# A change to a kernel

A Trainium2 kernel in Tile for eight cores. Each change is traced through the code before it is run; then its result is given, and at the end why.

## The inputs

From the reference program:

~~~python
kernel_name = 'mk_cond_seq_d2_seqx_r4_6b415d'
~~~

The reference program's inputs, by name, type and shape, before any split over the cores:

~~~text
x: bfloat16 [32, 64, 256]
cond_256: bfloat16 [32, 64]
L0_cond_norm_w: bfloat16 [256, 64]
L0_cond_up_w: bfloat16 [2048, 256]
L0_cond_down_w: bfloat16 [256, 1024]
L1_cond_Wd: bfloat16 [128, 256]
L1_cond_bd: bfloat16 [128]
L1_cond_Wu: bfloat16 [256, 128]
L1_cond_bu: bfloat16 [256]
L1_cond_Wdd: bfloat16 [32768, 64]
L1_cond_bdd: bfloat16 [32768]
L1_cond_Wdu: bfloat16 [32768, 64]
L1_cond_bdu: bfloat16 [32768]
~~~

## The kernel

This version passes the check below.

~~~python
from concourse import mybir, bass
BF = mybir.dt.bfloat16
F16 = mybir.dt.float16
F32 = mybir.dt.float32
AF = mybir.ActivationFunctionType
ALU = mybir.AluOpType
AX = mybir.AxisListType
CORES = ("core_a", "core_b", "hbm")
def input_shard_spec():
    return {
        "x": (CORES, None, None),
        "L0_cond_up_w": (CORES, None),
        "L0_cond_down_w": (None, CORES),
        "L1_cond_Wdd": (CORES, None),
        "L1_cond_bdd": (CORES,),
        "L1_cond_Wdu": (CORES, None),
        "L1_cond_bdu": (CORES,),
        "L1_cond_Wd": (CORES, None),
        "L1_cond_Wu": (CORES, None),
    }
def kernel(tc, ins, outs):
    nc = tc.nc
    with tc.sbuf_pool(name="sb", bufs=1) as sb, tc.psum_pool(name="ps", bufs=8) as ps:
        with tc.manual_schedule():
            body(tc, nc, ins, outs[0], sb, ps)
def body(tc, nc, ins, out, sb, ps):
    V, S, G, T = nc.vector, nc.scalar, nc.gpsimd, nc.tensor
    groups = [list(range(8))]
    def tile(shape, dt, name):
        return sb.tile(shape, dt, name=name)
    zz = tile([128, 512], BF, "zz")
    def bank(dt=F32, fill=0, n=512):
        b = ps.tile([128, 512], F32, name="bk")
        for _ in range(fill):
            T.matmul(b[:, 0:n], zz[:, 0:128], zz[:, 0:n], start=True, stop=True)
        return b[:] if dt is F32 else b[:].bitcast(dt)
    xn = tile([128, 2, 256], BF, "xn")
    dnat = tile([128, 2, 128], BF, "dnat")
    upn = tile([128, 2, 256], BF, "upn")
    wdn = tile([128, 32, 64], BF, "wdn")
    wun = tile([128, 8, 4, 64], BF, "wun")
    bwd = tile([32, 256], BF, "bwd")
    bwu = tile([64, 128], BF, "bwu")
    bdn = tile([128, 1], BF, "bdn")
    bub = tile([128, 256], BF, "bub")
    cn = tile([32, 64], BF, "cn")
    nwn = tile([128, 2, 64], BF, "nwn")
    ld = nc.sync.dma_start
    ld(out=upn[:], in_=ins["L0_cond_up_w"].rearrange("(k p) d -> p k d", p=128))
    ld(out=nwn[:], in_=ins["L0_cond_norm_w"].rearrange("(p c) h -> p c h", c=2))
    ld(out=cn[:], in_=ins["cond_256"][:, :])
    ld(out=xn[:], in_=ins["x"].rearrange("b s d -> (b s) d").rearrange("(t p) d -> p t d", p=128))
    ld(out=dnat[:], in_=ins["L0_cond_down_w"].rearrange("(p c) f -> p c f", c=2))
    wdl = ins["L1_cond_Wdd"].rearrange("(p t) h -> p t h", p=128)
    ld(out=wdn[:, 0:16], in_=wdl[:, 0:16])
    V.memset(zz[:], 0.0)
    ident = tile([128, 128], BF, "ident")
    G.memset(ident[:], 0.0)
    G.affine_select(out=ident[:], in_=ident[:], pattern=[[-1, 128]], compare_op=ALU.not_equal,
                    fill=1.0, base=0, channel_multiplier=1)
    mhalf = tile([128, 2], F32, "mhalf")
    V.memset(mhalf[:], -0.5)
    gw = tile([128, 1], F32, "gw")
    S.activation(gw[:], mhalf[:, 0:1], AF.Gelu)
    cblk = tile([128, 64], BF, "cblk")
    V.memset(cblk[:], 0.0)
    ones = tile([128, 128], F32, "ones")
    V.memset(ones[:], 1.0)
    mag = tile([128, 2], F32, "mag")
    V.memset(mag[:, 0:1], -1536.0)
    V.memset(mag[:, 1:2], 1536.0)
    identp = tile([128, 128], BF, "identp")
    V.tensor_copy(identp[:].rearrange("p (e n) -> p e n", e=8), ident[:].rearrange("p (n e) -> p e n", e=8))
    identh = tile([128, 128], F16, "identh")
    V.tensor_copy(identh[:], ident[:])
    ident10 = tile([128, 128], BF, "ident10")
    V.tensor_scalar(ident10[:], ident[:], 10.0, None, op0=ALU.mult)
    identf = tile([128, 128], F32, "identf")
    V.tensor_copy(identf[:], ident[:])
    pid = V.partition_id()
    upT = tile([128, 2, 8, 2, 128], BF, "upT")
    rsum_all = tile([128, 8, 1], F32, "rsum_all")
    tT = tile([128, 8, 256], BF, "tT")
    wdT = tile([128, 8, 32, 4], BF, "wdT")
    wuT = tile([128, 8, 32, 4], BF, "wuT")
    every = tile([128, 2, 8, 256], BF, "every")
    with tc.collective(replica_groups=groups, sems=8,
                       shared_outs=[upT[:], rsum_all[:], tT[:], wdT[:], wuT[:], every[:]]) as cc:
        s_u0, s_u1, s_rs, s_t, s_wd, s_wu, s_o0, s_o1 = cc.sems
        upm = tile([128, 2, 2, 128], BF, "upm")
        def up_send(k):
            sem = (s_u0, s_u1)[k]
            inc = cc.remote_dma_broadcast_einops(
                upT[:, k].rearrange("p r c f -> p r (c f)"), upm[:, k].rearrange("p c f -> p (c f)"),
                remote_sem=sem, repeat="R p f -> S p R f")
            cc.wait_inc(sem, inc, acquire=[upT[:, k]])
        for k in range(2):
            ptu = bank(BF, fill=(9, 0)[k], n=256)
            for c in range(2):
                T.transpose(ptu[:, c * 128:(c + 1) * 128], upn[:, k, c * 128:(c + 1) * 128], ident[:])
            (V.tensor_copy, S.copy)[k](upm[:, k].rearrange("p c f -> p (c f)"), ptu[:, 0:256])
        up_send(0)
        G.memset(wdn[0:1, 16, 0:2], 0.0)
        ld(out=wdn[:, 16:32], in_=wdl[:, 16:32])
        ld(out=bwd[0:16, :], in_=ins["L1_cond_Wd"][:, :])
        ld(out=bwd[16:32, :], in_=ins["L1_cond_bdd"].rearrange("(n d) -> n d", d=256))
        ld(out=bwu[0:32, :], in_=ins["L1_cond_Wu"][:, :])
        ld(out=bwu[32:64, :], in_=ins["L1_cond_bdu"].rearrange("(d n) -> d n", n=128))
        ptc = bank(BF)
        for c in range(2):
            T.transpose(ptc[0:64, 128 + c * 128:256 + c * 128], nwn[:, c, :], ident[:])
        for g in range(2):
            T.transpose(ptc[g * 64:(g + 1) * 64, 0:32], cn[:], ident[0:32, 0:32])
        nwT = tile([64, 256], BF, "nwT")
        V.tensor_copy(nwT[:].rearrange("h (p c) -> h c p", c=2),
                      ptc[0:64, 128:384].rearrange("h (c p) -> h c p", c=2))
        V.tensor_copy(cblk[0:64, 0:32], ptc[0:64, 0:32])
        ptx = bank(BF, fill=1)
        for t in range(2):
            for c in range(2):
                T.transpose(ptx[:, (t * 2 + c) * 128:(t * 2 + c + 1) * 128], xn[:, t, c * 128:(c + 1) * 128],
                            ident[:])
        pscale = bank()
        for c in range(2):
            T.matmul(pscale[:, c * 32:c * 32 + 32], nwT[:, c * 128:(c + 1) * 128], cblk[0:64, 0:32],
                     start=True, stop=True)
        rsum = tile([128, 1], F32, "rsum")
        V.tensor_reduce(rsum[:], dnat[:], axis=AX.XY, op=ALU.add, apply_absolute_value=True)
        inc = cc.remote_dma_broadcast_einops(rsum_all[:], rsum[:], remote_sem=s_rs, repeat="R p f -> S p R f")
        cc.wait_inc(s_rs, inc, acquire=[rsum_all[:]])
        ms = tile([128, 2], F32, "ms")
        sq = tile([128, 256], BF, "sq")
        for t in range(2):
            S.activation(sq[:], xn[:, t, :], AF.Square, accum_out=ms[:, t:t + 1])
        up_send(1)
        G.memset(wun[:, 0, 0, 0:2], 0.0)
        wuv = ins["L1_cond_Wdu"].rearrange("(d4 dl n ni) h -> d4 n dl (ni h)", d4=4, dl=8, ni=4)
        for d4 in range(4):
            ld(out=wun[d4 * 32:(d4 + 1) * 32].rearrange("p dl ni h -> p dl (ni h)"), in_=wuv[d4])
        ld(out=bdn[:], in_=ins["L1_cond_bd"][:].unsqueeze(1))
        ld(out=bub[:], in_=ins["L1_cond_bu"][:].unsqueeze(0).broadcast_to([128, 256]))
        mse = tile([128, 2], F32, "mse")
        G.tensor_scalar(mse[:], ms[:], 1.0 / 256.0, 1e-6, op0=ALU.mult, op1=ALU.add)
        rs = tile([128, 2], F32, "rs")
        G.tensor_tensor(rs[:], mse[:], mhalf[:], op=ALU.pow)
        st = {}
        h = tile([128, 2, 1024], BF, "h")
        am2 = tile([128, 2, 2], F32, "am2")
        flo = tile([128, 2], F32, "flo")
        G.tensor_tensor(flo[:], mse[:], rs[:], op=ALU.mult)
        G.tensor_scalar(flo[:], flo[:], 1e-5 / 127.0, 0.0, op0=ALU.mult, op1=ALU.add)
        scaleT = tile([128, 2, 4], F32, "scaleT")
        V.tensor_scalar(scaleT[:], pscale[:, 0:64].rearrange("p (c b) -> p c b", c=2)[:, :, bass.ds(pid * 4, 4)],
                        1.0, None, op0=ALU.add)
        xsT = tile([128, 2, 2, 128], BF, "xsT")
        for t in range(2):
            V.tensor_tensor(
                xsT[:, t].rearrange("p c (b s) -> p c b s", b=2),
                ptx[:, t * 256:(t + 1) * 256].rearrange("p (c b s) -> p c b s", c=2, b=2),
                scaleT[:, :, 2 * t:2 * t + 2].unsqueeze(3).broadcast_to([128, 2, 2, 64]), op=ALU.mult)
        xp = tile([128, 2, 256], BF, "xp")
        V.tensor_copy(cblk[64:128, 32:64], ptc[64:128, 0:32])
        def permute_x(t):
            G.tensor_copy(xp[:, t].rearrange("p (g j e) -> p g j e", g=2, j=16),
                          xn[:, t].rearrange("p (e j g) -> p g j e", e=8, j=16))
        xTp = tile([128, 2, 2, 128], BF, "xTp")
        xb = tile([128, 2, 256], BF, "xb")
        def xp_transpose():
            st["pxp"] = pxp = bank(BF)
            for t in range(2):
                for g in range(2):
                    T.transpose(pxp[:, (t * 2 + g) * 128:(t * 2 + g + 1) * 128], xp[:, t, g * 128:(g + 1) * 128],
                                ident[:])
        def xp_evac():
            S.copy(xTp[:].rearrange("p t g k -> p (t g k)"), st["pxp"][:, 0:512])
        bdf = tile([128, 1], F32, "bdf")
        bwp = tile([32, 256], BF, "bwp")
        g_ = tile([128, 2, 2, 512], BF, "g_")
        pgs, pvs = {}, {}
        def up_mm(gate, t, k, fill=0):
            p = bank(fill=fill)
            (pgs if gate else pvs)[t, k] = p
            for c in range(2):
                T.matmul(p.rearrange("p (r f) -> p r f", r=4), xsT[:, t, c, :],
                         upT[:, k, gate * 4:gate * 4 + 4, c, :], start=(c == 0), stop=(c == 1))
        def gelu(t, a):
            S.activation(g_[:, t, a, :], pgs[t, a], AF.Gelu, scale=rs[:, t:t + 1])
        def val_copy(t, a):
            v = tile([128, 512], BF, "v%d%d" % (t, a))
            S.copy(v[:], pvs[t, a])
            pvs[t, a] = v[:]
        def mul(t, a, eng=V):
            eng.tensor_tensor(h[:, t, a * 512:(a + 1) * 512], pvs[t, a], g_[:, t, a, :], op=ALU.mult)
        def red(t, a):
            V.tensor_reduce(am2[:, t, a:a + 1], h[:, t, a * 512:(a + 1) * 512], axis=AX.X, op=ALU.max,
                            apply_absolute_value=True)
        wm = tile([128, 1], F32, "wm")
        rsw = tile([128, 2], F32, "rsw")
        tmine = tile([128, 256], BF, "tmine")
        tclip = tile([128, 2, 128], F32, "tclip")
        tern = tile([128, 2, 128], F16, "tern")
        def weight_sum():
            st["rtot"] = rtot = tile([128, 1], F32, "rtot")
            V.tensor_reduce(rtot[:], rsum_all[:], axis=AX.XY, op=ALU.add)
        def weight_mean():
            pm = bank()
            T.matmul(pm[:, 0:1], ones[:], st["rtot"][:], start=True, stop=True)
            V.tensor_scalar(wm[:], pm[:, 0:1], 1.0 / (256.0 * 1024.0), 1e-5, op0=ALU.mult, op1=ALU.max)
            st["ws"] = ws = tile([128, 1], F32, "ws")
            V.reciprocal(ws[:], wm[:])
            G.tensor_scalar(rsw[:], rs[:], wm[:, 0:1], 0.0, op0=ALU.mult, op1=ALU.add)
        def ternary(step):
            if step == 0:
                V.tensor_scalar(tclip[:], dnat[:], st["ws"][:, 0:1], 1.0, op0=ALU.mult, op1=ALU.min)
            else:
                V.tensor_scalar(tern[:], tclip[:], -1.0, 1536.0, op0=ALU.max, op1=ALU.add)
        def tern_transpose():
            ptt = bank(F16)
            for c in range(2):
                T.transpose(ptt[:, c * 128:(c + 1) * 128], tern[:, c, :], identh[:])
            S.activation(tmine[:].rearrange("p (g j e) -> p g j e", g=2, j=16),
                         ptt[:, 0:256].rearrange("p (g e j) -> p g j e", g=2, e=8), AF.Identity, bias=mag[:, 0:1])
            inc = cc.remote_dma_broadcast_einops(tT[:], tmine[:], remote_sem=s_t, repeat="R p f -> S p R f")
            cc.wait_inc(s_t, inc, acquire=[tT[:]])
        wdnT = tile([128, 2048], BF, "wdnT")
        wunT = tile([128, 16, 32, 4], BF, "wunT")
        wdS = tile([128, 8, 32, 4], BF, "wdS")
        wuS = tile([128, 8, 32, 4], BF, "wuS")
        wdv = wdnT[:].rearrange("p (m n) -> p n m", n=16)
        bdT = tile([128, 16, 2], BF, "bdT")
        buT = tile([128, 32], BF, "buT")
        def base_transpose():
            pb = bank(BF)
            for g in range(2):
                T.transpose(pb[:, g * 32:(g + 1) * 32], bwp[:, g * 128:(g + 1) * 128], ident[0:32, 0:32])
            T.transpose(pb[:, 64:128], bwu[:], ident[0:64, 0:64])
            st["pb"] = pb
        def base_scale():
            pbs = tile([128, 128], BF, "pbs")
            S.copy(pbs[:], st["pb"][:, 0:128])
            b2 = pbs[:, 0:64].rearrange("p (g k n) -> p k n g", g=2, k=2)
            for o, w, d in ((bdT[:], b2[:, 0], b2[:, 1]), (buT[:], pbs[:, 64:96], pbs[:, 96:128])):
                t10 = tile([128, 32], F32, "t10")
                t10v = t10[:] if len(w.shape) == 2 else t10[:].rearrange("p (n g) -> p n g", g=2)
                G.tensor_scalar(t10v, w, 10.0, 0.0, op0=ALU.mult, op1=ALU.add)
                G.tensor_tensor(o, t10v, d, op=ALU.add)
        def wd_transpose(half, fill=0):
            st["wd", half] = pt1 = bank(BF, fill=fill, n=256)
            for k in range(8):
                j = half * 8 + k
                T.transpose(pt1[:, k * 128:(k + 1) * 128], wdn[:, 2 * j:2 * j + 2, :].rearrange("p t h -> p (t h)"),
                            identp[:])
        def wd_evac(half, eng):
            eng(wdnT[:, half * 1024:(half + 1) * 1024], st["wd", half])
        def wd_mm(nh):
            ph = bank()
            for k in range(8):
                T.matmul(ph[:, k * 64:(k + 1) * 64], wdv[:, nh * 8 + k, :], cblk[:], start=True, stop=True)
            part = wdS[:, :, nh * 16:(nh + 1) * 16, :]
            S.copy(part, ph.rearrange("p (k s b) -> p s k b", s=8, b=4))
            base = bdT[:].rearrange("p n g -> p (n g)")[:, nh * 16:(nh + 1) * 16]
            G.tensor_tensor(part, part, base.unsqueeze(1).unsqueeze(3).broadcast_to([128, 8, 16, 4]), op=ALU.add)
        def wd_send():
            inc = cc.remote_dma_broadcast_einops(
                wdT[:].rearrange("p r k b -> p r (k b)"), wdS[:].rearrange("p s k b -> p s (k b)"),
                remote_sem=s_wd, rearrange="R P S F -> S P R F")
            cc.wait_inc(s_wd, inc, acquire=[wdT[:]])
        def wu_transpose(dlh, eng):
            pt1 = bank(BF)
            for g in range(2):
                for ni in range(4):
                    T.transpose(pt1[g * 64:(g + 1) * 64, ni * 128:(ni + 1) * 128], wun[:, 2 * dlh + g, ni, :], ident[:])
            eng(wunT[:, dlh * 4:dlh * 4 + 4].rearrange("p d n i -> p i d n"),
                pt1[:, 0:512].rearrange("p (i d n) -> p i d n", i=4, d=4))
        def wu_mm(dh):
            ph = bank()
            for k in range(8):
                d4, dlh = dh * 2 + k // 4, k % 4
                T.matmul(ph[:, k * 64:(k + 1) * 64], wunT[:, dlh * 4 + d4].rearrange("p n i -> p (n i)"), cblk[:],
                         start=True, stop=True)
            st["pwu", dh] = ph
        def wu_evac(dh):
            ph = st["pwu", dh]
            base = buT[:, dh * 16:(dh + 1) * 16]
            V.tensor_tensor(wuS[:, :, dh * 16:(dh + 1) * 16, :], ph.rearrange("p (d s b) -> p s d b", s=8, b=4),
                            base.unsqueeze(1).unsqueeze(3).broadcast_to([128, 8, 16, 4]), op=ALU.add)
        def wu_send():
            inc = cc.remote_dma_broadcast_einops(
                wuT[:].rearrange("p r d b -> p r (d b)"), wuS[:].rearrange("p s d b -> p s (d b)"),
                remote_sem=s_wu, rearrange="R P S F -> S P R F")
            cc.wait_inc(s_wu, inc, acquire=[wuT[:]])
        mine = tile([128, 2, 256], BF, "mine")
        wdTv = wdT[:].rearrange("p r (n g) b -> p g b (r n)", g=2)
        wuTv = wuT[:].rearrange("p r d b -> p b (r d)")
        qT = tile([128, 2, 8, 128], BF, "qT")
        def floor(t):
            pre = tile([128, 1], F32, "pre%d" % t)
            V.scalar_tensor_tensor(out=pre[:], in0=am2[:, t, 0:1], scalar=1.0 / 127.0, in1=flo[:, t:t + 1],
                                   op0=ALU.mult, op1=ALU.max)
            st["pre", t] = pre
        def scales(t):
            amc = tile([128, 1], F32, "amc%d" % t)
            V.tensor_scalar(amc[:], am2[:, t, 1:2], 1.0 / 127.0, st["pre", t][:, 0:1], op0=ALU.mult, op1=ALU.max)
            qs = tile([128, 1], F32, "qs%d" % t)
            V.reciprocal(qs[:], amc[:])
            st["qs", t], st["amc", t] = qs, amc
        def quant(t, eng=V):
            st["q", t] = q = tile([128, 1024], F16, "q%d" % t)
            eng.tensor_scalar(q[:], h[:, t], st["qs", t][:, 0:1], 1536.0, op0=ALU.mult, op1=ALU.add)
        def q_transpose(t, engs=(0, 0), fill=0):
            for k in range(2):
                ptq = bank(F16, fill=fill if k == 0 else 0)
                for c in range(4):
                    T.transpose(ptq[:, c * 128:(c + 1) * 128],
                                st["q", t][:, k * 512 + c * 128:k * 512 + (c + 1) * 128], identh[:])
                o = qT[:, t, k * 4:k * 4 + 4].rearrange("p c k -> p (c k)")
                if engs[k]:
                    S.activation(o, ptq[:, 0:512], AF.Identity, bias=mag[:, 0:1])
                else:
                    V.tensor_scalar(o, ptq[:, 0:512], -1536.0, None, op0=ALU.add)
        def ys_row(t):
            dg = tile([128, 128], F32, "dg%d" % t)
            G.tensor_scalar(dg[:], identf[:], st["amc", t][:, 0:1], rsw[:, t:t + 1], op0=ALU.mult, op1=ALU.mult)
            st["dg", t] = dg
        def ys_spread(t):
            dg = st["dg", t]
            pr = bank()
            T.matmul(pr[:, 0:128], ones[:], dg[:], start=True, stop=True)
            st["ysr", t] = r = tile([128, 128], F32, "ysr%d" % t)
            S.copy(r[:], pr[:, 0:128])
        def down(t, gs=(0, 1)):
            if gs[0] == 0:
                st["py", t] = bank()
            py = st["py", t]
            for g in gs:
                for c in range(8):
                    T.matmul(py[:, g * 128:(g + 1) * 128], tT[:, c % 4 * 2 + c // 4, g * 128:(g + 1) * 128],
                             qT[:, t, c, :], start=(c == 0), stop=(c == 7))
        def down_scale(t):
            st["z", t] = z = tile([128, 2, 128], BF, "z%d" % t)
            V.tensor_tensor(z[:], st["py", t][:, 0:256].rearrange("p (g k) -> p g k", g=2),
                            st["ysr", t][:].unsqueeze(1).broadcast_to([128, 2, 128]), op=ALU.mult)
        def ad_down(t, part):
            if part == 0:
                st["pd", t] = bank()
            pd, r = st["pd", t], (xTp[:, t] if part == 0 else st["z", t][:])
            for b in range(2):
                for g in range(2):
                    T.matmul(pd[:, b * 64:(b + 1) * 64], wdTv[:, g, 2 * t + b, :], r[:, g, b * 64:(b + 1) * 64],
                             start=(part == 0 and b == 0 and g == 0), stop=(part == 1 and b == 1 and g == 1))
        def ad_relu(t):
            dnT = tile([128, 128], BF, "dnT%d" % t)
            S.activation(dnT[:], st["pd", t][:, 0:128], AF.Relu, bias=bdf[:, 0:1], scale=0.1)
            st["dnT", t] = dnT
        def residual(t):
            st["pu", t] = pu = bank()
            puv = pu[:, 0:256].rearrange("p (e j g) -> p g j e", e=8, j=16)
            for g in range(2):
                T.matmul(puv[:, g], st["z", t][:, g, :], ident10[:], start=(g == 0), stop=False)
        def ad_up(t):
            pu = st["pu", t]
            for b in range(2):
                T.matmul(pu[b * 64:(b + 1) * 64, 0:256], st["dnT", t][:, b * 64:(b + 1) * 64],
                         wuTv[:, 2 * t + b, :], start=False, stop=True)
            V.scalar_tensor_tensor(out=mine[:, t, :], in0=pu[:, 0:256], scalar=0.1, in1=xb[:, t, :],
                                   op0=ALU.mult, op1=ALU.add)
        def send(t):
            sem = (s_o0, s_o1)[t]
            inc = cc.remote_dma_broadcast_einops(every[:, t], mine[:, t, :], remote_sem=sem, repeat="R p f -> S p R f")
            cc.wait_inc(sem, inc, acquire=[every[:, t]])
        permute_x(0)
        permute_x(1)
        wd_transpose(0, fill=1)
        wd_evac(0, V.tensor_copy)
        up_mm(1, 0, 0)
        gelu(0, 0)
        up_mm(0, 0, 0)
        up_mm(1, 1, 0)
        gelu(1, 0)
        weight_sum()
        mul(0, 0)
        weight_mean()
        G.tensor_copy(bwp[:].rearrange("n (g j e) -> n g j e", g=2, j=16),
                      bwd[:].rearrange("n (e j g) -> n g j e", e=8, j=16))
        up_mm(0, 1, 0)
        val_copy(1, 0)
        ternary(0)
        red(0, 0)
        ternary(1)
        mul(1, 0, G)
        wd_transpose(1)
        up_mm(1, 0, 1)
        gelu(0, 1)
        wd_evac(1, S.copy)
        up_mm(0, 0, 1)
        up_mm(1, 1, 1)
        gelu(1, 1)
        base_transpose()
        tern_transpose()
        xp_transpose()
        base_scale()
        G.tensor_copy(bdf[:], bdn[:])
        up_mm(0, 1, 1)
        floor(0)
        mul(0, 1)
        red(0, 1)
        red(1, 0)
        scales(0)
        floor(1)
        quant(0, G)
        mul(1, 1)
        red(1, 1)
        scales(1)
        quant(1)
        wd_mm(0)
        wd_mm(1)
        wd_send()
        for k in range(4):
            wu_transpose(k, S.copy)
        q_transpose(0, (0, 0))
        ys_row(0)
        ys_row(1)
        G.tensor_tensor(xb[:], xn[:], bub[:].unsqueeze(1).broadcast_to([128, 2, 256]), op=ALU.add)
        q_transpose(1, (1, 1))
        wu_mm(0)
        wu_mm(1)
        wu_evac(0)
        wu_evac(1)
        wu_send()
        ys_spread(0)
        xp_evac()
        down(0)
        ys_spread(1)
        down_scale(0)
        ad_down(0, 0)
        ad_down(1, 0)
        down(1, (0,))
        ad_down(0, 1)
        ad_relu(0)
        residual(0)
        down(1, (1,))
        down_scale(1)
        ad_up(0)
        send(0)
        ad_down(1, 1)
        ad_relu(1)
        residual(1)
        ad_up(1)
        send(1)
        ov = out.rearrange("b s d -> (b s) d").rearrange("(r t p) d -> t p r d", p=128, t=2)
        for t in range(2):
            nc.sync.dma_start(out=ov[t], in_=every[:, t])
~~~

## The check

Each version is built for the chip and then run in the instruction-level simulator with its race detector on. The run must end, and the outputs must be finite and agree with the reference within bounds. A version can fail by a data race, a semaphore race, a deadlock, NaN or inf, wrong values, a read of memory that it has not written, or a refusal by the build. The simulator fills memory that was never written with NaN and refuses most reads of bytes that still belong to an earlier tile. Tile gives a tile its slot at its first write; tiles of one tag take their slots in the order in which the code first writes them, while other ready work may be reordered; a deadlock over slots is found when the kernel is built.

## Change 1, to the kernel above

~~~diff
--- before.py
+++ after.py
@@ -173,6 +173,8 @@
                                 ident[:])
         def xp_evac():
             S.copy(xTp[:].rearrange("p t g k -> p (t g k)"), st["pxp"][:, 0:512])
+        seld = tile([32, 16], BF, "seld")
+        selu = tile([64, 32], BF, "selu")
         bdf = tile([128, 1], F32, "bdf")
         bwp = tile([32, 256], BF, "bwp")
         g_ = tile([128, 2, 2, 512], BF, "g_")
@@ -191,8 +193,8 @@
             pvs[t, a] = v[:]
         def mul(t, a, eng=V):
             eng.tensor_tensor(h[:, t, a * 512:(a + 1) * 512], pvs[t, a], g_[:, t, a, :], op=ALU.mult)
-        def red(t, a):
-            V.tensor_reduce(am2[:, t, a:a + 1], h[:, t, a * 512:(a + 1) * 512], axis=AX.X, op=ALU.max,
+        def red(t, a, eng=V):
+            eng.tensor_reduce(am2[:, t, a:a + 1], h[:, t, a * 512:(a + 1) * 512], axis=AX.X, op=ALU.max,
                             apply_absolute_value=True)
         wm = tile([128, 1], F32, "wm")
         rsw = tile([128, 2], F32, "rsw")
@@ -227,23 +229,14 @@
         wdS = tile([128, 8, 32, 4], BF, "wdS")
         wuS = tile([128, 8, 32, 4], BF, "wuS")
         wdv = wdnT[:].rearrange("p (m n) -> p n m", n=16)
-        bdT = tile([128, 16, 2], BF, "bdT")
-        buT = tile([128, 32], BF, "buT")
-        def base_transpose():
-            pb = bank(BF)
+        bduT = tile([128, 64], BF, "bduT")
+        def base_mm():
+            pb = bank()
+            o = pb[:, 0:32].rearrange("p (n g) -> p g n", g=2)
             for g in range(2):
-                T.transpose(pb[:, g * 32:(g + 1) * 32], bwp[:, g * 128:(g + 1) * 128], ident[0:32, 0:32])
-            T.transpose(pb[:, 64:128], bwu[:], ident[0:64, 0:64])
-            st["pb"] = pb
-        def base_scale():
-            pbs = tile([128, 128], BF, "pbs")
-            S.copy(pbs[:], st["pb"][:, 0:128])
-            b2 = pbs[:, 0:64].rearrange("p (g k n) -> p k n g", g=2, k=2)
-            for o, w, d in ((bdT[:], b2[:, 0], b2[:, 1]), (buT[:], pbs[:, 64:96], pbs[:, 96:128])):
-                t10 = tile([128, 32], F32, "t10")
-                t10v = t10[:] if len(w.shape) == 2 else t10[:].rearrange("p (n g) -> p n g", g=2)
-                G.tensor_scalar(t10v, w, 10.0, 0.0, op0=ALU.mult, op1=ALU.add)
-                G.tensor_tensor(o, t10v, d, op=ALU.add)
+                T.matmul(o[:, g], bwp[:, g * 128:(g + 1) * 128], seld[:], start=True, stop=True)
+            T.matmul(pb[:, 32:64], bwu[:], selu[:], start=True, stop=True)
+            S.copy(bduT[:], pb[:, 0:64])
         def wd_transpose(half, fill=0):
             st["wd", half] = pt1 = bank(BF, fill=fill, n=256)
             for k in range(8):
@@ -258,7 +251,7 @@
                 T.matmul(ph[:, k * 64:(k + 1) * 64], wdv[:, nh * 8 + k, :], cblk[:], start=True, stop=True)
             part = wdS[:, :, nh * 16:(nh + 1) * 16, :]
             S.copy(part, ph.rearrange("p (k s b) -> p s k b", s=8, b=4))
-            base = bdT[:].rearrange("p n g -> p (n g)")[:, nh * 16:(nh + 1) * 16]
+            base = bduT[:, nh * 16:(nh + 1) * 16]
             G.tensor_tensor(part, part, base.unsqueeze(1).unsqueeze(3).broadcast_to([128, 8, 16, 4]), op=ALU.add)
         def wd_send():
             inc = cc.remote_dma_broadcast_einops(
@@ -281,7 +274,7 @@
             st["pwu", dh] = ph
         def wu_evac(dh):
             ph = st["pwu", dh]
-            base = buT[:, dh * 16:(dh + 1) * 16]
+            base = bduT[:, 32 + dh * 16:48 + dh * 16]
             V.tensor_tensor(wuS[:, :, dh * 16:(dh + 1) * 16, :], ph.rearrange("p (d s b) -> p s d b", s=8, b=4),
                             base.unsqueeze(1).unsqueeze(3).broadcast_to([128, 8, 16, 4]), op=ALU.add)
         def wu_send():
@@ -368,6 +361,8 @@
             sem = (s_o0, s_o1)[t]
             inc = cc.remote_dma_broadcast_einops(every[:, t], mine[:, t, :], remote_sem=sem, repeat="R p f -> S p R f")
             cc.wait_inc(sem, inc, acquire=[every[:, t]])
+        G.tensor_tensor(seld[:], ident10[0:32, 0:16], ident[0:32, 16:32], op=ALU.add)
+        G.tensor_tensor(selu[:], ident10[0:64, 0:32], ident[0:64, 32:64], op=ALU.add)
         permute_x(0)
         permute_x(1)
         wd_transpose(0, fill=1)
@@ -395,21 +390,19 @@
         up_mm(0, 0, 1)
         up_mm(1, 1, 1)
         gelu(1, 1)
-        base_transpose()
         tern_transpose()
+        base_mm()
         xp_transpose()
-        base_scale()
-        G.tensor_copy(bdf[:], bdn[:])
         up_mm(0, 1, 1)
         floor(0)
         mul(0, 1)
         red(0, 1)
-        red(1, 0)
         scales(0)
         floor(1)
         quant(0, G)
         mul(1, 1)
         red(1, 1)
+        red(1, 0)
         scales(1)
         quant(1)
         wd_mm(0)
@@ -417,20 +410,20 @@
         wd_send()
         for k in range(4):
             wu_transpose(k, S.copy)
+        G.tensor_copy(bdf[:], bdn[:])
         q_transpose(0, (0, 0))
         ys_row(0)
         ys_row(1)
         G.tensor_tensor(xb[:], xn[:], bub[:].unsqueeze(1).broadcast_to([128, 2, 256]), op=ALU.add)
-        q_transpose(1, (1, 1))
+        q_transpose(1, (0, 0))
         wu_mm(0)
         wu_mm(1)
+        xp_evac()
         wu_evac(0)
         wu_evac(1)
         wu_send()
+        down(0)
         ys_spread(0)
-        xp_evac()
-        down(0)
-        ys_spread(1)
         down_scale(0)
         ad_down(0, 0)
         ad_down(1, 0)
@@ -438,6 +431,7 @@
         ad_down(0, 1)
         ad_relu(0)
         residual(0)
+        ys_spread(1)
         down(1, (1,))
         down_scale(1)
         ad_up(0)
~~~

### Trace

**1. The diff, hunk by hunk.**
- New SBUF tiles `seld` [32,16] and `selu` [64,32], BF.
- `red` gains `eng=V`.
- `bdT`, `buT`, `base_transpose` and `base_scale` (with tiles `pbs`, `t10`) go. `bduT` [128,64] and `base_mm` come, using one F32 bank.
- `wd_mm` and `wu_evac` take `base` from `bduT`.
- Two GpSimd adds before `permute_x(0)` write `seld` and `selu`.
- `base_mm()` is called after `tern_transpose()`, and the `bdf` copy moves later.
- `red(1, 0)` moves from before `scales(0)` to after `red(1, 1)`.
- `q_transpose(1)` uses V for both evacuations.
- `xp_evac` moves earlier. `ys_spread(0)` follows `down(0)`, and `ys_spread(1)` comes after `residual(0)`.

**2. `seld` and `selu`: are they written before use, with the right values?** `ident10[0:32, 0:16]` has 10 at (n,n) for n 0..15. `ident[0:32, 16:32]` has 1 at (16+n,n). The sum is 10 in row n and 1 in row 16+n. `ident10` is written by V and `ident` by G, both well above. The inputs start at partition 0, the operands are all SBUF, and GpSimd may do the op. `selu` has 10 at (d,d) and 1 at (32+d,d), d 0..31. Every byte of both tiles is written by the two adds placed ahead of `permute_x(0)`, and `base_mm` is called later in the code.

**3. `base_mm` values.** `bwp` rows 0..15 come from `L1_cond_Wd` and rows 16..31 from `L1_cond_bdd`, permuted by the G copy called before `up_mm(0, 1, 0)`. For g=0 the matmul has K=32, lhsT [32,128] and rhs [32,16]. It writes `o[:, 0]`, which is columns 0,2,..,30, with 10*Wd[n]+bdd[n]. g=1 writes columns 1,3,..,31. The third matmul has K=64 and writes columns 32..63 with 10*Wu+bdu. The old `bdT` was [128, n, g] flattened, so column n*2+g matches `bduT[:, nh * 16:(nh + 1) * 16]`. The old `buT` column d is now 32+d, and `32 + dh * 16:48 + dh * 16` gives 32..47 for dh=0 and 48..63 for dh=1, inside 64.

**4. Does `start=True` three times in one bank lose data?** The Trainium skill's PSUM page says `first_mm` clears the bits over the bank, not the data, and overwrites only the named elements. Each of the three groups is a single matmul with no later accumulation, and their columns are disjoint. Columns 0..63 are all written before `S.copy(bduT[:], pb[:, 0:64])`. The product is summed in fp32 and rounded once to BF. The old path also rounded once after a transpose. No loss.

**5. `red` with an engine argument.** Every call, `red(0, 0)`, `red(0, 1)`, `red(1, 1)`, `red(1, 0)`, leaves `eng` at V. No reduction goes to another engine.

**6. The order of the scale chain.** Is each column of `am2` written before it is read? `am2` is [128,2,2] and is never memset. Its only writer is `red(t, a)`, which writes `am2[:, t, a:a + 1]`. In the new order:
- `red(0, 0)` writes am2[:,0,0].
- `floor(0)` reads am2[:,0,0]: written.
- `mul(0, 1)` and `red(0, 1)` write h and then am2[:,0,1].
- `scales(0)` reads am2[:,0,1] and `pre0`: written.
- `floor(1)` runs `V.scalar_tensor_tensor(out=pre[:], in0=am2[:, t, 0:1], ...)` with t=1, so it reads am2[:,1,0].
- `quant(0, G)`, `mul(1, 1)`, `red(1, 1)` write am2[:,1,1].
- `red(1, 0)` writes am2[:,1,0] only here.

The old text had `red(1, 0)` ahead of `scales(0)`, and so ahead of `floor(1)`. Now the read stands first.

**7. Could scheduling repair that order?** Dependencies are taken from the order of tile accesses in the code. With the read first, the pair is a write after a read: `red(1, 0)` must follow `floor(1)`. Both are on V too, and the kernel is under `tc.manual_schedule()`. No loop makes an earlier trip, and `body` is called once. `am2` has a name of its own in a `bufs=1` pool, so no earlier tile of its tag left values there. The four bytes per partition at am2[:,1,0] are unwritten at the read on every schedule.

**8. What follows from the read?** `pre1` = max(unwritten/127, flo). If NaN survives, `amc1`, `qs1` and `q1` are NaN. If max dropped NaN, `amc1` would miss the first half of the row. Either consequence comes after the read itself, which touches memory never written.

**9. `bdf` and `xb`.** The `bdf` copy now stands before `q_transpose(0)`, and its reader `ad_relu(0)` comes much later. `bdn` is loaded by DMA earlier.

**10. `q_transpose(1, (0, 0))`.** V computes ptq−1536 on F16 PSUM input into BF `qT[:, 1]`, the same form as t=0. V reads one PSUM input and writes SBUF, which is legal. `identh` and `q1` are written before it.

**11. `xp_evac` and the spreads.** `pxp` is written in `xp_transpose()`, well before. The readers of `xTp`, which `xp_evac` writes, are `ad_down(0, 0)` and `ad_down(1, 0)`, and they follow. `ys_spread(0)` comes after `down(0)` and before `down_scale(0)`, which reads `ysr0`. `ys_spread(1)` comes before `down_scale(1)`. `dg0` and `dg1` exist from `ys_row`.

**12. Banks under `bufs=8`.** Around the second spread the holders are py0 (released by `down_scale(0)`), pd0, pd1, py1, pu0 and pr. That is at most six, and `down(1, (1,))` reuses py1 rather than asking for a new bank. The earlier evacuation of `pxp` frees a bank sooner. Every freeing reader has its inputs ready, so no cycle of slots shows.

**13. Semaphores.** No send or `wait_inc` is added, removed or given another semaphore. `wd_send` and `wu_send` still follow their writers.

**14. Weighing.** The new base matmuls, the selector tiles and the moved spreads close. The fault is the moved `red(1, 0)`: `floor(1)` reads am2[:,1,0] ahead of its only writer, on every schedule and every core. NaN or a wrong scale for t=1 ranks behind it as a consequence. The forecast is a failure by a read of never-written memory, with NaN as the next most likely way it is reported.

Verdict before the run: it reads memory that it has not written, or goes out of bounds (chance of passing: 3 in 100).

### Result

The version read memory that it had not written, or went out of bounds.

~~~text
concourse.bass_interp.WorkerFailure: Worker process crashed during simulation: 1 (exit code 1), 2 (exit code 1), 3 (exit code 1), 4 (exit code 1), 5 (exit code 1), 6 (exit code 1), 7 (exit code 1), 8 (exit code 1)
Worker 1 raised RuntimeError: Attempt to read data for sbuf tensor am2_221 (id: 42) accessed memory that's uninitialized
(The other workers' errors are in this exception's `raised`, and on stderr.)
~~~

## Trying a fix

Step 6 found this fault: the message names `am2_221`, the tile `am2`, as uninitialized, and `floor(1)` reads am2[:,1,0] before `red(1, 0)`, its only writer. A repair must put that write ahead of the read; moving `red(1, 0)` back before `scales(0)` does so and leaves the rest of the change.

~~~diff
--- before.py
+++ after.py
@@ -398,4 +398,5 @@
         mul(0, 1)
         red(0, 1)
+        red(1, 0)
         scales(0)
         floor(1)
@@ -403,5 +404,4 @@
         mul(1, 1)
         red(1, 1)
-        red(1, 0)
         scales(1)
         quant(1)
~~~

All four columns of `am2` are now written before `floor` and `scales` read them, in the order of the passing kernel. `red(1, 0)` needs only `mul(1, 0, G)`, called far earlier. What may still be hidden is a second fault in the base matmuls, with their stepped PSUM output and 32 or 64 rows. `base_mm` frees its bank at once, and at most six banks are held late, so both risks look small. Chance of passing: 88 in 100.

The patched version passed the check.

The run confirms that writing am2[:,1,0] ahead of `floor(1)` is enough for the check; the patched version was not run on a chip. The patch cures the order and adds no more of it than the passing kernel had. It gives up one part of the change, the later place of `red(1, 0)` on Vector. The base matmuls and moved spreads passed together, none tested alone.

## Why change 1 failed

The deciding rule is that an on-chip column that a Vector instruction reads needs its first write ahead of that read in code order, because Tile takes dependencies from that order and a later write can only wait for the read. It comes from the code and the check's rule on unwritten memory. Before the change, the place of `red(1, 0)` ahead of `scales(0)` protected the read. From the code, a chip would take leftover SBUF bytes into `pre1`, and `scales(1)` would lack the maximum over columns 0 to 511 of `h[:, 1]`.

The trace in hindsight. The forecast was right. Step 6 decided it by listing `am2` columns against their readers, and step 7 showed that scheduling cannot turn the pair round. Step 8's doubt, whether NaN would survive the max, is not settled, because the failing run stopped at the read. The patched version leaves `base_mm`, the selector tiles, the moved `xp_evac` and both spreads as they were, so the closures in steps 2 to 4 and 9 to 13 agree with its pass in the simulator. Step 12's remark that no slot cycle shows was argued without a full count of the banks; both versions were built and reached simulation, which supports it.

To carry over. When a change moves a reduction that fills one column of a shared statistics tile, list every reader of that column, helpers such as `floor(t)` included, and check that each still comes after the writer in code order.
